# Decoder layer: self-attention, cross-attention and routed experts in float32

A Trainium2 kernel in raw Bass, and a series of changes to it. Each change is traced through the code, then its result is given.

The kernel runs three blocks in turn: self-attention over groups of four batches and eight 128-column chunks, cross-attention over 32 batches, and routed experts over 32 tiles of 128 slots. In each block the sync, gpsimd, tensor, scalar and vector engines run their own software-pipelined loops, so one position of a loop handles different stages of neighbouring chunks, batches or tiles. Matrix products land in PSUM banks, the scalar and vector engines evacuate them, and many operands are split into a high and a low float32r part. Most two-slot buffers are indexed by chunk, group, batch or tile parity. Every hand-over is ordered by a semaphore that counts finished stages, and a consumer waits for the count of its own chunk, group, batch or tile.

## The inputs

The reference program's inputs, by name, type and shape:

~~~text
x: float32 [32, 100, 256]
ctx_1024: float32 [32, 361, 256]
mask_BxS2_bk0: bool [32, 361]
L0_attn_WQ: float32 [16, 256, 64]
L0_attn_WK: float32 [16, 256, 64]
L0_attn_WV_down: float32 [16, 256, 64]
L0_attn_WV_up: float32 [16, 64, 256]
L0_xattn_q_w: float32 [256, 256]
L0_xattn_q_b: float32 [256]
L0_xattn_kv_w: float32 [256, 512]
L0_xattn_kv_b: float32 [512]
L0_xattn_proj_w: float32 [256, 256]
L0_xattn_proj_b: float32 [256]
L0_ffn_router_w: float32 [8, 256]
L0_ffn_gate_w: float32 [8, 704, 256]
L0_ffn_up_w: float32 [8, 704, 256]
L0_ffn_down_w: float32 [8, 256, 704]
~~~

## The kernel

This version passes the check below. Parts that the changes do not touch are left out, as marked.

~~~python
from contextlib import ExitStack
from math import prod
import concourse.bass as bass
from concourse import mybir
F32 = mybir.dt.float32
F32R = mybir.dt.float32r
U8 = mybir.dt.uint8
U32 = mybir.dt.uint32
I32 = mybir.dt.int32
ALU = mybir.AluOpType
ACT = mybir.ActivationFunctionType
AX_X = mybir.AxisListType.X
B, S, E = 32, 100, 256
KE = E // 128
EPS = 1e-5
N1, D1 = 16, 64
C1 = N1 * D1 // 128
GB = 4
G1 = B // GB
GS = GB * S
BELOW = -3.0e38
N2, D2 = 16, 16
S2 = 361
PARTS = [(0, 5), (5, 5), (10, 6)]
PR = 96
MASK_ROW, MAX_ROW = 96, 97
CTX = [(0, 121), (121, 120), (241, 120)]
TILES = [(p, S * h0 + w * i, w) for p, (h0, n) in enumerate(PARTS)
         for w in [S * n // (4 if n == 5 else 5)] for i in range(S * n // w)]
RUNS = [(0, 0, 500), (1, 500, 500), (2, 1000, 300), (2, 1300, 300)]
MASKED = -2.0 ** 100
X, FF = 8, 704
FC = -(-FF // 128)
QF = FF // 2
SLOTS = 128
NT = (B * S + X * (SLOTS - 1)) // SLOTS
CT = B * S // SLOTS
def wait(eng, sem, value):
    if isinstance(value, int) and value <= 0:
        return
    eng.wait_ge(sem, value)
def self_attention(nc, io, mem):
    take, take_more = mem["gate_up"], mem["down"]
    raw = lambda t: t.bitcast(F32)
    with ExitStack() as ctx:
        sb = lambda name, shape, dt=F32: ctx.enter_context(nc.sbuf_tensor(name, shape, dt))
        sem = lambda name: ctx.enter_context(nc.semaphore(name))
        bank = [ctx.enter_context(nc.psum_tensor(f"a_bank{i}", [128, 512], F32)) for i in range(8)]
# ... lines 49 to 91 left out
        def schedule(stages):
# ... lines 93 to 100 left out
            return positions
        def run(eng, stages):
            positions = schedule(stages)
            positions(0, 0, first=True)
            positions(1, 1)
            with eng.Fori(1, G1 // 2) as pair:
                for u in range(2):
                    positions(2 * pair + u, u)
            positions(G1, 0, last=True)
        block = ctx.enter_context(nc.Block())
        @block.sync
        def _(sp):
# ... lines 113 to 118 left out
            sp.dma_start(below[:, :], io["below"]).then_inc(consts_in, 16)
            sp.dma_start(ident[:, :], io["ident"]).then_inc(consts_in, 16)
            sp.dma_start(w[2], io["wv"]).then_inc(w_in[2], 16)
            sp.dma_start(wu, io["wu"]).then_inc(wu_in, 16)
# ... lines 123 to 139 left out
        def _(pe):
            def project(i, ps, c, u):
                cols = slice(128 * c, 128 * c + 128)
                for j, (half, x) in enumerate(((w_hi[i], x_hi), (w_lo[i], x_hi), (w_hi[i], x_lo))):
                    for k in range(KE):
                        last = pe.matmul(ps[:, 0:GS], half[:, k, cols], x[:, u, k, :],
                                         start=(j == k == 0), stop=(j == 2 and k == KE - 1))
                return last
# ... lines 148 to 155 left out
            def score(g, c, n, u):
                pe.wait_ge(q_evac, n + 1)
                pe.wait_ge(k_evac, n + 1)
                for i in range(2):
# ... lines 160 to 189 left out
        def _(act):
            def evacuate(g, c, n, u):
                act.wait_ge(q_ready, n + 1)
                wait(act, scores_ready, 2 * n - 2)
                for h in range(2):
                    rows = slice(64 * h, 64 * h + 64)
                    last = act.activation(q_blk[rows, c % 2, :, h, :], q_ps[rows, 0:GS].rearrange("p (b s) -> p b s", b=GB),
                                          ACT.Copy, scale=D1 ** -0.5)
                last.then_inc(q_evac, 1)
                act.wait_ge(k_ready, n + 1)
                act.activation(kT[:, c % 2, :], k_ps[:, 0:GS], ACT.Copy).then_inc(k_evac, 1)
            def exps(g, c, n, u):
                wait(act, diag_ready, n - 1)
                wait(act, share_ready, n - 1)
                for i in range(2):
                    act.wait_ge(max_ready, 2 * n + 1 + i)
                    for b in range(GB):
                        last = act.activation(probs[:, c % 2, i, b, :], scores[:, c % 2, i, b, :], ACT.Exp,
                                              bias=neg_max[:, c % 2, i, b:b + 1],
                                              accum_out=total[:, c % 2, i, b:b + 1])
                last.then_inc(exp_done, 1)
            def share_copy(g, c, n, u):
                act.wait_ge(shareT_ready, n + 1)
                wait(act, v_scaled, n - 1)
                act.activation(shareT[:, c % 2, :], share_ps[:, 0:GS], ACT.Copy, scale=1.0 / N1).then_inc(shareT_evac, 1)
            def tokens_hi(g, u):
                act.wait_ge(xT_in, 16 * g + 16)
                wait(act, v_ready, C1 * (g - 1))
                act.activation(x_hi[:, u], x_raw, ACT.Copy).then_inc(x_hi_made, 1)
            def next_tokens_hi(g, c, n, u):
                if c == 4:
                    tokens_hi(g + 1, 1 - u)
            tokens_hi(0, 0)
            for i in range(3):
                act.wait_ge(w_in[i], 16)
                act.activation(w_hi[i][:, :, :], w[i], ACT.Copy).then_inc(w_hi_made, 1)
            act.wait_ge(half_set, 2)
            run(act, [(0, evacuate), (2, exps), (4, share_copy), (0, next_tokens_hi)])
        @block.gpsimd
        def _(pool):
            def pick(g, c, n, u):
                pool.wait_ge(exp_done, n + 1)
                wait(pool, sums_ready, n - 1)
                eye = ident[0:S, 0:S].unsqueeze(1).to_broadcast([S, 2 * GB, S])
                pool.tensor_tensor(diag[:, c % 2].rearrange("s i b t -> s (i b) t"),
                                   probs[:, c % 2].rearrange("s i b t -> s (i b) t"), eye, ALU.mult).then_inc(diag_ready, 1)
            def inverse_root(g, c, n, u):
                if c == C1 - 1:
                    pool.wait_ge(var_ready, g + 1)
                    pool.tensor_tensor(rstd[:, :], veps[:, :], half[:, :], ALU.pow).then_inc(rstd_ready, 1)
            pool.memset(half[:, :], -0.5).then_inc(half_set, 1)
            pool.wait_ge(half_set, 1)
            pool.memset(q_blk[:, :, :, :, :], 0.0).then_inc(half_set, 1)
            pool.wait_ge(consts_in, 32)
            run(pool, [(2, pick), (7, inverse_root)])
        @block.vector
        def _(dve):
            def mask(g, c, n, u):
                for i in range(2):
                    dve.wait_ge(scores_ready, 2 * n + 1 + i)
# ... lines 250 to 259 left out
                for i in range(2):
                    dve.wait_ge(masked, 2 * n + 1 + i)
                    dve.tensor_reduce(neg_max[:, c % 2, i], scores[:, c % 2, i], AX_X, ALU.max,
                                      negate=True).then_inc(max_ready, 1)
            def shares(g, c, n, u):
                dve.wait_ge(diag_ready, n + 1)
                wait(dve, share_ready, n)
# ... lines 267 to 271 left out
                dve.tensor_tensor(share[:, c % 2].rearrange("s b (h d) -> s (b h) d", h=2), wide(top), wide(inv),
                                  ALU.mult).then_inc(share_ready, 1)
            def scale_values(g, c, n, u):
                dve.wait_ge(shareT_evac, n + 1)
                dve.wait_ge(v_ready, n + 1)
                wait(dve, delta_steps, n - 1)
                dve.tensor_tensor(vT[:, c % 2, :], v_ps[:, 0:GS], shareT[:, c % 2, :], ALU.mult).then_inc(v_scaled, 1)
            def add_up(g, c, n, u):
                if c < C1 - 1:
                    return
                dve.wait_ge(delta_steps, C1 * g + C1)
                dve.wait_ge(x_in, 16 * g + 16)
                wait(dve, x1_out, 16 * g)
                for b in range(GB):
                    dve.scalar_tensor_tensor(out=y[:, b, :], in0=x_nat[:, b, :], scalar=2.0,
                                             in1=delta_ps[b // 2][0:S, E * (b % 2):E * (b % 2) + E],
                                             op0=ALU.mult, op1=ALU.add).then_inc(added, 1)
            def statistics(g, c, n, u):
                if c < C1 - 1:
                    return
                for b in range(GB):
                    dve.wait_ge(added, GB * g + b + 1)
                    dve.bn_stats(stats[:, b, :], y[:, b, :]).then_inc(stats_done, 1)
                dve.wait_ge(stats_done, 2 * GB * g + GB)
                dve.memset(pause[:, :], 0.0)
                for b in range(GB):
                    dve.bn_aggr(mv[:, b, :], stats[:, b, :]).then_inc(stats_done, 1)
                dve.wait_ge(stats_done, 2 * GB * g + 2 * GB)
                dve.tensor_scalar(veps[:, :], mv[:, :, 1], EPS, None, ALU.add).then_inc(var_ready, 1)
            def normalize(g, c, n, u):
                if c < C1 - 1:
                    return
                dve.wait_ge(rstd_ready, g + 1)
                for b in range(GB):
                    last = dve.tensor_scalar(y[:, b, :], y[:, b, :], mv[:, b, 0:1], rstd[:, b:b + 1],
                                             ALU.subtract, ALU.mult)
                last.then_inc(x1_ready, 1)
            def tokens_lo(g, u):
                dve.wait_ge(x_hi_made, g + 1)
                wait(dve, v_ready, C1 * (g - 1))
                dve.tensor_tensor(x_lo[:, u], x_raw, raw(x_hi[:, u]), ALU.subtract).then_inc(x_split, 1)
            def next_tokens_lo(g, c, n, u):
                if c == 5:
                    tokens_lo(g + 1, 1 - u)
            tokens_lo(0, 0)
            for i in range(3):
                dve.wait_ge(w_hi_made, i + 1)
                dve.tensor_tensor(w_lo[i][:, :, :], w[i], raw(w_hi[i][:, :, :]), ALU.subtract).then_inc(w_split, 1)
            dve.wait_ge(consts_in, 32)
            run(dve, [(7, add_up), (5, scale_values), (1, mask), (3, shares), (7, statistics), (8, normalize), (0, next_tokens_lo)])
def cross_attention(nc, io, mem):
    wq, wp, oh = mem["q_w"], mem["p_w"], mem["choice"]
    with ExitStack() as ctx:
        SC = S2 + S2 % 2
        raw = lambda t: t.bitcast(F32)
        sb = lambda name, shape, dt=F32: ctx.enter_context(nc.sbuf_tensor(name, shape, dt))
        sem = lambda name: ctx.enter_context(nc.semaphore(name))
        bank = [ctx.enter_context(nc.psum_tensor(f"b_bank{i}", [128, 512], F32)) for i in range(8)]
# ... lines 330 to 379 left out
        x2T_ready, x2T_evac, logits_ready, picked = (sem(n) for n in (
            "b_x2T_ready", "b_x2T_evac", "b_logits_ready", "b_picked"))
        def run(eng, position):
            for b in range(4):
                position(b, b % 2)
            with eng.Fori(2, B // 2 - 1) as pair:
                for p in range(2):
                    position(2 * pair + p, p)
            for b in range(B - 2, B + 2):
                position(b, b % 2)
        def live(b):
            return not isinstance(b, int) or 0 <= b < B
        def slot(b, p):
            return b - p + 2
        ROWS = ((v[:, :, :, :, :], 0.0), (v[:, :, :, :, D2:D2 + 1], 1.0), (raw(k_hi[PR:PR + 2, :, :, :]), 1.0),
                (raw(k_lo[PR:PR + 2, :, :, :]), 0.0), (raw(q_hi[PR:PR + 2, :, :]), 1.0),
                (raw(q_lo[PR:PR + 2, :, :]), 0.0), (half[:, :], -0.5), (zeros, 0.0),
                (zeros[:, E:E + 1], float(B * S)))
        passes = lambda hi_a, lo_a, hi_b, lo_b: ((hi_a, hi_b), (lo_a, hi_b), (hi_a, lo_b))
        block = ctx.enter_context(nc.Block())
        @block.sync
        def _(sp):
            for dst, src in ((ident[:, :], io["ident"]), (q_bias[:, :], io["q_b"]), (k_bias[:, :], io["k_b"]),
# ... lines 403 to 405 left out
                sp.dma_start(dst, src).then_inc(consts_in, 16)
            sp.dma_start(mask_u8[:, :], io["mask"]).then_inc(mask_read, 16)
            sp.wait_ge(mask_made, 2)
            sp.dma_start(io["mask_f"], mask_f[:, :]).then_inc(mask_out, 16)
            sp.wait_ge(mask_out, 16)
            sp.wait_ge(ones_set, len(ROWS))
            def load(b, p):
                if not live(b):
                    return
                wait(sp, x1T_ready, b - 1)
                sp.dma_start(x1_nat[:, p, :], io["x1"][bass.ds(b * S, S), :]).then_inc(x1_in[p], 16)
                wait(sp, shifted_ready, 12 * (b - 1))
                for part in range(3):
                    sp.dma_start(raw(k_hi[MASK_ROW:MASK_ROW + 1, p, part, :]), io["mask_f"][bass.ds(b, 1), :]).then_inc(mask_in[p], 16)
            def load_context(b):
                if live(b):
                    wait(sp, c_split, b)
                    sp.dma_start(c_T, io["ctxT"][bass.ds(b, 1)].rearrange("a p k s -> (a p) k s")).then_inc(ctx_in, 16)
            def fetch(b):
                sp.dma_start(mem["gate_up"][:, bass.ds(b * FF, 2 * FF)], io["gate_up"][bass.ds(b * 64, 128), :])\
                  .then_inc(mem["gate_up_in"], 16)
            def position(b, p):
                if live(b) and p == 0 and not (isinstance(b, int) and b == 2 * (X * KE - 1)):
                    fetch(b)
                if live(b - 1):
                    wait(sp, added, b - 1)
                    sp.dma_start(x1_res[:, :], io["x1"][bass.ds((b - 1) * S, S), :]).then_inc(res_in, 16)
                if live(b - 2):
                    sp.wait_ge(x2_ready, b - 1)
                    sp.dma_start(io["x2"][bass.ds((b - 2) * S, S), :], y[:, p, :]).then_inc(x2_out[p], 16)
                load(b + 1, 1 - p)
                if live(b):
                    for i, (q, m) in enumerate(((q_hi, max_hi), (q_lo, max_lo))):
                        sp.wait_ge((max_hi_made, maxT_evac)[i], 2 * b + 2)
                        sp.dma_start(raw(q[MAX_ROW:MAX_ROW + 1, p, 0:1000]).rearrange("o (t w) -> o t w", t=8),
                                     raw(m[0:8, 0, 0:125])).then_inc(max_in[p], 16)
                        sp.dma_start(raw(q[MAX_ROW:MAX_ROW + 1, p, 1000:1600]).rearrange("o (t w) -> o t w", t=5),
                                     raw(m[0:5, 1, 0:120])).then_inc(max_in[p], 16)
                load_context(b + 2)
            load(0, 0)
# ... lines 446 to 454 left out
        def _(pool):
            for n, (rows, value) in enumerate(ROWS):
                pool.memset(rows, value).then_inc(ones_set, 1)
                pool.wait_ge(ones_set, n + 1)
            pool.wait_ge(consts_in, 16 * 12)
            def position(b, p):
                if live(b):
                    wait(pool, shifted_ready, 12 * (b - 1))
                for i, (blk, q) in enumerate(((q_hi, qT_hi), (q_lo, qT_lo))):
                    if live(b):
                        pool.wait_ge(q_split, 2 * b + i + 1)
                        for part, (h0, n) in enumerate(PARTS):
                            cols = blk[0:PR, p, S * h0:S * (h0 + n)].rearrange("r (h s) -> r h s", h=n)
                            pool.tensor_tensor(cols, raw(q[:, part, :]).unsqueeze(1).to_broadcast([PR, n, S]),
                                               block_of[:, h0:h0 + n].unsqueeze(2).to_broadcast([PR, n, S]),
                                               ALU.mult).then_inc(blk_ready, 1)
                    if i == 0 and live(b - 2):
                        pool.wait_ge(var_ready, b - 1)
                        pool.tensor_tensor(rstd[:, :], veps[:, :], half[:, :], ALU.pow).then_inc(rstd_ready, 1)
            run(pool, position)
        @block.tensor
        def _(pe):
            pe.wait_ge(consts_in, 16 * 12)
            pe.wait_ge(ones_set, len(ROWS))
            pe.wait_ge(w_split, 2)
            def turn_x1(b, p):
                pe.wait_ge(x1_in[p], 8 * slot(b, p))
                wait(pe, q_evac, b)
                for k in range(KE):
                    last = pe.transpose(front_ps[:, S * k:S * k + S], x1_nat[:, p, 128 * k:128 * k + 128], ident[0:S, 0:S])
                last.then_inc(x1T_ready, 1)
            def front(b, p):
                pe.wait_ge(c_split, b + 1)
                wait(pe, max_done, 13 * b)
                for part in range(3):
                    for i, (w, c) in enumerate(passes(wk_hi, wk_lo, c_hi, c_lo)):
                        for k in range(KE):
                            last = pe.matmul(stream_ps[part][0:PR, 0:SC], w[:, k, PR * part:PR * part + PR], c[:, p, k, :],
                                             start=(i == k == 0), stop=(i == 2 and k == KE - 1))
                    last.then_inc(k_ready, 1)
                pe.wait_ge(x1T_evac, b + 1)
                for part in range(3):
                    for k in range(KE):
                        last = pe.matmul(front_ps[0:PR, S * (2 + part):S * (3 + part)], wq[:, k, PR * part:PR * part + PR],
                                         x1_T[:, k, :], start=(k == 0), stop=(k == KE - 1))
                last.then_inc(q_ready, 1)
            def values(b, p):
                for i, (c0, n) in enumerate(CTX):
# ... lines 503 to 508 left out
            def rows(b, p, t):
                part, col, w = TILES[t]
                if t == 0:
                    pe.wait_ge(k_evac, 3 * b + 3)
                    pe.wait_ge(mask_in[p], 24 * slot(b, p))
                pe.wait_ge(blk_ready, 6 * b + part + 1)
                if t < 3:
                    pe.wait_ge(v_evac, 3 * b + t + 1)
                else:
                    pe.wait_ge(max_done, 13 * b + t - 2)
                pe.matmul(stream_ps[t % 3][0:w, 0:SC], q_hi[0:MASK_ROW + 1, p, col:col + w],
                          k_hi[0:MASK_ROW + 1, p, part, :], start=True, stop=True).then_inc(score_ready, 1)
            def maxima(b, p):
                pe.wait_ge(max_done, 13 * b + 13)
                wait(pe, o_evac, b)
                pe.transpose(o_ps[0:8, 0:125], neg_max[0:125, 0:8], ident[0:125, 0:125])
                pe.transpose(o_ps[0:5, 128:248], neg_max[0:120, 8:13], ident[0:120, 0:120]).then_inc(maxT_ready, 1)
            def shifted(b, p, r, j):
                part, col, w = RUNS[r]
                c0, n = CTX[j]
                if r == j == 0:
                    pe.wait_ge(max_in[p], 32 * slot(b, p))
                    pe.wait_ge(blk_ready, 6 * b + 6)
                e = 3 * r + j
                wait(pe, exp_done, 12 * b + e - 1)
                for i, (k, q) in enumerate(passes(k_hi, k_lo, q_hi, q_lo)):
                    last = pe.matmul(exp_ps[e % 2][0:n, 0:w], k[0:MAX_ROW + 1, p, part, c0:c0 + n],
                                     q[0:MAX_ROW + 1, p, col:col + w], start=(i == 0), stop=(i == 2))
                last.then_inc(shifted_ready, 1)
            def attend(b, p, quad):
                pe.wait_ge(exp_done, 12 * b + 3 * quad + 3)
                if quad == 0:
                    pe.wait_ge(v_evac, 3 * b + 3)
                    pe.wait_ge(maxT_evac, 2 * b + 2)
                for j, (c0, n) in enumerate(CTX):
                    for q in range(4):
                        h = 4 * quad + q
                        last = pe.matmul(o_ps[32 * q:32 * q + 32, S * quad:S * quad + S], v[0:n, p, j, h, :],
                                         probs[0:n, j, S * h:S * h + S], start=(j == 0), stop=(j == 2),
                                         tile_position=(0, 32 * q))
                if quad == 3:
                    last.then_inc(o_ready, 1)
            def sums(b):
                pe.wait_ge(o_evac, b + 1)
                wait(pe, picked, 4 * (b - 1) + 2)
                pe.matmul(misc_ps[:, 0:4 * S], sum_of[:, :], o_raw, start=True, stop=True).then_inc(sums_ready, 1)
            def project(b):
                pe.wait_ge(o_normed, b + 1)
                for quad in range(4):
                    last = pe.matmul(misc_ps[0:S, 0:E], o_T[:, S * quad:S * quad + S], wp[:, quad, :],
                                     start=(quad == 0), stop=(quad == 3))
                last.then_inc(y_ready, 1)
# ... lines 561 to 567 left out
                for k in range(KE):
                    last = pe.matmul(misc_ps[0:S, 0:X], x2_T[:, k, :], router[:, k, :], start=(k == 0), stop=(k == KE - 1))
                last.then_inc(logits_ready, 1)
            def position(b, p):
                now, then, old = live(b), live(b - 1), live(b - 2)
                if now:
                    front(b, p)
                if old:
                    project(b - 2)
                if now:
                    values(b, p)
                for r in range(4):
                    for j in range(3):
                        if then:
                            shifted(b - 1, 1 - p, r, j)
                        if now and 3 * r + j >= 1:
                            rows(b, p, 3 * r + j - 1)
                    if then and r >= 1:
                        attend(b - 1, 1 - p, r - 1)
                    if old and r == 1:
                        turn(b - 2, p)
                    if old and r == 2:
                        route(b - 2)
                if now:
                    rows(b, p, 11)
                    rows(b, p, 12)
                if then:
                    attend(b - 1, 1 - p, 3)
                if live(b + 1):
                    turn_x1(b + 1, 1 - p)
                if now:
                    maxima(b, p)
                if then:
                    sums(b - 1)
            turn_x1(0, 0)
            run(pe, position)
        @block.scalar
        def _(act):
            def exps(b, r):
                part, col, w = RUNS[r]
                for j, (c0, n) in enumerate(CTX):
                    e = 3 * r + j
                    act.wait_ge(shifted_ready, 12 * b + e + 1)
                    act.activation(probs[0:n, j, col:col + w], exp_ps[e % 2][0:n, 0:w], ACT.Exp).then_inc(exp_done, 1)
            def position(b, p):
                now, then, old = live(b), live(b - 1), live(b - 2)
                if now:
                    wait(act, shifted_ready, 12 * (b - 1))
                    for part in range(3):
                        act.wait_ge(k_ready, 3 * b + part + 1)
                        act.activation(k_hi[0:PR, p, part, :], stream_ps[part][0:PR, 0:SC], ACT.Identity,
                                       bias=k_bias[:, part:part + 1]).then_inc(k_hi_made, 1)
                if then:
                    wait(act, o_ready, b - 1)
                    exps(b - 1, 0)
                    exps(b - 1, 1)
                context_hi(b + 1, 1 - p)
                if old:
                    act.wait_ge(x2T_ready, b - 1)
                    wait(act, logits_ready, b - 2)
                    act.activation(x2_T[:, :, :], misc_ps[:, 0:KE * S].rearrange("p (k s) -> p k s", k=KE),
                                   ACT.Copy).then_inc(x2T_evac, 1)
                if then:
                    exps(b - 1, 2)
                    exps(b - 1, 3)
                    act.wait_ge(o_ready, b)
                    wait(act, o_normed, b - 1)
                    act.activation(o_raw, o_ps[:, 0:4 * S], ACT.Copy).then_inc(o_evac, 1)
                if now:
                    act.wait_ge(maxT_ready, b + 1)
                    if live(b - 1):
                        act.wait_ge(max_in[1 - p], 32 * slot(b - 1, 1 - p))
                    act.activation(max_hi[0:8, 0, 0:125], o_ps[0:8, 0:125], ACT.Copy).then_inc(max_hi_made, 1)
                    act.activation(max_hi[0:5, 1, 0:120], o_ps[0:5, 128:248], ACT.Copy).then_inc(max_hi_made, 1)
                x1_turned(b + 1)
            def x1_turned(b):
                if live(b):
                    act.wait_ge(x1T_ready, b + 1)
                    wait(act, q_ready, b)
                    act.activation(x1_T[:, :, :], front_ps[:, 0:KE * S].rearrange("p (k s) -> p k s", k=KE),
                                   ACT.Copy).then_inc(x1T_evac, 1)
            def context_hi(b, p):
                if live(b):
                    act.wait_ge(ctx_in, 16 * b + 16)
                    wait(act, v_ready, 3 * (b - 1))
                    act.activation(c_hi[:, p], c_T, ACT.Copy).then_inc(c_hi_made, 1)
            act.wait_ge(consts_in, 16 * 12)
            act.activation(wk_hi[:, :, :], mem["k_w"], ACT.Copy).then_inc(w_hi_made, 1)
            act.activation(wv_hi[:, :, :], mem["v_w"], ACT.Copy).then_inc(w_hi_made, 1)
            context_hi(0, 0)
            x1_turned(0)
            run(act, position)
        @block.vector
        def _(dve):
            dve.wait_ge(mask_read, 16)
            dve.memset(mask_f[:, S2:SC], MASKED).then_inc(mask_made, 1)
            dve.tensor_scalar(mask_f[:, 0:S2], mask_u8[:, :], MASKED, None, ALU.mult).then_inc(mask_made, 1)
            dve.wait_ge(consts_in, 16 * 12)
            dve.wait_ge(ones_set, len(ROWS))
            for i, (lo, hi, w) in enumerate(((wk_lo, wk_hi, mem["k_w"]), (wv_lo, wv_hi, mem["v_w"]))):
                dve.wait_ge(w_hi_made, i + 1)
                dve.tensor_tensor(lo[:, :, :], w, raw(hi[:, :, :]), ALU.subtract).then_inc(w_split, 1)
            def context_lo(b, p):
                if live(b):
                    dve.wait_ge(c_hi_made, b + 1)
                    wait(dve, v_ready, 3 * (b - 1))
                    dve.tensor_tensor(c_lo[:, p], c_T, raw(c_hi[:, p]), ALU.subtract).then_inc(c_split, 1)
            def keys_lo(b, p):
                wait(dve, shifted_ready, 12 * (b - 1))
                for part in range(3):
                    dve.wait_ge(k_hi_made, 3 * b + part + 1)
                    dve.scalar_tensor_tensor(out=k_lo[0:PR, p, part, :], in0=stream_ps[part][0:PR, 0:SC],
                                             scalar=k_bias[:, part:part + 1], in1=raw(k_hi[0:PR, p, part, :]),
                                             op0=ALU.add, op1=ALU.subtract).then_inc(k_evac, 1)
            def queries(b):
                dve.wait_ge(q_ready, b + 1)
                wait(dve, q_split, 2 * b)
                dve.tensor_tensor(q_T, front_ps[0:PR, 2 * S:5 * S].rearrange("r (t s) -> r t s", t=3),
                                  q_bias[:, :].unsqueeze(2).to_broadcast([PR, 3, S]), ALU.add).then_inc(q_evac, 1)
                dve.wait_ge(q_evac, b + 1)
                wait(dve, blk_ready, 6 * b)
                dve.tensor_copy(qT_hi[:, :, :], q_T).then_inc(q_split, 1)
                dve.wait_ge(q_split, 2 * b + 1)
                dve.tensor_tensor(qT_lo[:, :, :], q_T, raw(qT_hi[:, :, :]), ALU.subtract).then_inc(q_split, 1)
            def maxima_lo(b, p):
                dve.wait_ge(max_hi_made, 2 * b + 2)
                if live(b - 1):
                    dve.wait_ge(max_in[1 - p], 32 * slot(b - 1, 1 - p))
                dve.tensor_tensor(max_lo[0:5, 1, 0:120], o_ps[0:5, 128:248], raw(max_hi[0:5, 1, 0:120]),
                                  ALU.subtract).then_inc(maxT_evac, 1)
                dve.tensor_tensor(max_lo[0:8, 0, 0:125], o_ps[0:8, 0:125], raw(max_hi[0:8, 0, 0:125]),
                                  ALU.subtract).then_inc(maxT_evac, 1)
            def normalize(b, p):
                dve.wait_ge(rstd_ready, b + 1)
                dve.tensor_scalar(y[:, p, :], y[:, p, :], mv[:, p, 0:1], rstd[:, 0:1],
                                  ALU.subtract, ALU.mult).then_inc(x2_ready, 1)
            def pick(b):
# ... lines 705 to 723 left out
            def maxima(b, t0, t1):
                if t0 == 0:
                    wait(dve, maxT_ready, b)
                for t in range(t0, t1):
                    w = TILES[t][2]
                    dve.wait_ge(score_ready, 13 * b + t + 1)
                    dve.tensor_reduce(neg_max[0:w, t:t + 1], stream_ps[t % 3][0:w, 0:S2], AX_X, ALU.max,
                                      negate=True).then_inc(max_done, 1)
            def divide(b):
                dve.wait_ge(sums_ready, b + 1)
                wait(dve, o_normed, b)
                dve.reciprocal(inv, misc_ps[:, 0:4 * S]).then_inc(inv_ready, 1)
                dve.wait_ge(inv_ready, b + 1)
                wait(dve, y_ready, b)
                dve.tensor_tensor(o_T, o_raw, inv, ALU.mult).then_inc(o_normed, 1)
            def add_up(b, p):
                dve.wait_ge(y_ready, b + 1)
                dve.wait_ge(res_in, 16 * (b + 1))
# ... lines 742 to 749 left out
                dve.memset(pause[:, :], 0.0)
                dve.bn_aggr(mv[:, p, :], stats[:, :]).then_inc(stats_done, 1)
                dve.wait_ge(stats_done, 2 * b + 2)
                dve.tensor_scalar(veps[:, :], mv[:, p, 1:2], EPS, None, ALU.add).then_inc(var_ready, 1)
            def position(b, p):
                now, then, old = live(b), live(b - 1), live(b - 2)
                if now:
                    keys_lo(b, p)
                    queries(b)
                if old:
                    add_up(b - 2, p)
                if now:
                    biased(b, p)
                    maxima(b, 0, 2)
                if old:
                    normalize(b - 2, p)
                if now:
                    maxima(b, 2, 6)
                context_lo(b + 1, 1 - p)
                if now:
                    maxima(b, 6, 9)
                if old:
                    pick(b - 2)
                if now:
                    maxima(b, 9, 13)
                    maxima_lo(b, p)
                if then:
                    divide(b - 1)
            context_lo(0, 0)
            run(dve, position)
def experts(nc, io, mem):
    gu, dn, oh, gu_in = mem["gate_up"], mem["down"], mem["choice"], mem["gate_up_in"]
    with ExitStack() as ctx:
        sb = lambda name, shape, dt=F32: ctx.enter_context(nc.sbuf_tensor(name, shape, dt))
        sem = lambda name: ctx.enter_context(nc.semaphore(name))
        bank = [ctx.enter_context(nc.psum_tensor(f"c_bank{i}", [128, 512], F32)) for i in range(8)]
# ... lines 786 to 821 left out
        added, stats_done, var_ready, rstd_ready, out_ready = (sem(n) for n in (
            "c_added", "c_stats_done", "c_var_ready", "c_rstd_ready", "c_out_ready"))
        def run(eng, position):
            for j in range(4):
                position(j, j % 4)
            with eng.Fori(1, NT // 4 - 1) as four:
                for q in range(4):
                    position(4 * four + q, q)
            for j in range(NT - 4, NT + 2):
                position(j, j % 4)
        def live(j):
            return not isinstance(j, int) or 0 <= j < NT
        block = ctx.enter_context(nc.Block())
        @block.sync
        def _(sp):
            for dst, src in ((earlier[:, :], io["earlier"]), (ones[:, :], io["ones"]), (full[:, :], io["full"]),
                             (tile_no[:, :], io["tile_no"]), (ident[:, :], io["ident"])):
                sp.dma_start(dst, src).then_inc(consts_in, 16)
            sp.dma_start(number[:, :], io["number"]).then_inc(consts_in, 16)
            for i in range(4):
                of = slice(B // 4 * i, B // 4 * (i + 1))
                sp.dma_start(x2[:, of, 0:E], io["x2"].rearrange("(b s) e -> s b e", s=S)[:, of]).then_inc(x2_in[i], 16)
            gu_last = gu[:, X - 1, KE - 1, :]
            sp.dma_start(gu_last, io["gate_up"][(X * KE - 1) * 128:, :]).then_inc(gu_in, 16)
            for x in range(X):
                sp.dma_start(dn[:, x], io["down"][x]).then_inc(dn_in, 16)
            def load(j, q):
                if live(j):
                    wait(sp, added, j - 3)
                    sp.dma_start(x_tile[:, q, :], io["sorted"][bass.ds(j * SLOTS, SLOTS), :]).then_inc(tile_in[q], 16)
            def position(j, q):
                load(j + 2, (q + 2) % 4)
            sp.wait_ge(scattered, 16 * B)
            for j in range(2):
                load(j, j)
            run(sp, position)
            for p in range(2):
                sp.wait_ge(out_out[p], 16 * (NT // 2))
        @block.gpsimd
        def _(pool):
            pool.memset(half[:, :], -0.5).then_inc(half_set, 1)
            pool.wait_ge(half_set, 1)
            pool.memset(h_T[FF - 128 * (FC - 1):, FC - 1, :], 0.0).then_inc(half_set, 1)
            pool.wait_ge(slots_ready, 1)
            pool.wait_ge(numbered, 1)
            for b in range(B):
                if b % (B // 4) == 0:
                    pool.wait_ge(x2_in[b // (B // 4)], 16)
                pool.indirect_dma_start(out=io["sorted"], out_offset=bass.IndirectOffsetOnAxis(ap=slot_of[:, b:b + 1], axis=0),
                                        in_=x2[:, b, :], in_offset=None).then_inc(scattered, 16)
            pool.wait_ge(half_set, 2)
            def position(j, q):
                p = q % 2
                if live(j - 2):
                    pool.wait_ge(out_ready, j - 1)
                if live(j - 1):
                    pool.wait_ge(var_ready, j)
                    pool.tensor_tensor(rstd[:, 1 - p:2 - p], veps[:, :], half[:, :], ALU.pow).then_inc(rstd_ready, 1)
                if live(j - 2):
                    pool.indirect_dma_start(out=io["out"].rearrange("b s e -> (b s) e"),
                                            out_offset=bass.IndirectOffsetOnAxis(ap=token[:, p:p + 1], axis=0),
                                            in_=y[:, p, :], in_offset=None, bounds_check=B * S - 1,
                                            oob_is_err=False).then_inc(out_out[p], 16)
            run(pool, position)
        @block.tensor
# ... lines 887 to 929 left out
            def position(j, q):
                p = q % 2
                if live(j - 1):
                    turn_hidden(j - 1, 1 - p)
                if live(j):
                    gate_up(j, p)
                if live(j + 1):
                    turn(j + 1, (q + 1) % 4)
                if live(j - 1):
                    down(j - 1, 1 - p)
# ... lines 940 to 946 left out
        def _(act):
            def turned_tile(j, p):
                act.wait_ge(xT_ready, j + 1)
                wait(act, up_ready, 2 * (j - 1))
                act.activation(x_T[:, p].rearrange("p k s -> p (k s)"), xT_ps[:, 0:KE * SLOTS], ACT.Copy).then_inc(xT_evac, 1)
            def position(j, q):
                p = q % 2
                if live(j - 1):
                    act.wait_ge(hT_ready, j)
                    wait(act, y_ready, j - 1)
                    act.activation(h_T[:, 4, :], hT_ps[1][:, 0:SLOTS], ACT.Copy).then_inc(hT_evac_b, 1)
                    act.activation(h_T[0:FF - 640, 5, :], hT_ps[1][0:FF - 640, SLOTS:2 * SLOTS], ACT.Copy).then_inc(hT_evac_b, 1)
                if live(j):
                    for h in range(2):
                        act.wait_ge(gate_ready, 2 * j + h + 1)
                        wait(act, gated, 2 * (j - 1) + h + 1)
                        act.activation(gate[:, h, :], gate_ps[h][:, 0:QF], ACT.Silu).then_inc(silu_done, 1)
                if live(j + 1):
                    turned_tile(j + 1, 1 - p)
            turned_tile(0, 0)
            run(act, position)
        @block.vector
        def _(dve):
            steps = [0]
            def then(instruction):
                steps[0] += 1
                instruction.then_inc(math, 1)
                dve.wait_ge(math, steps[0])
# ... lines 975 to 1007 left out
            dve.tensor_copy(slot_of[:, :], slot_f[:, :]).then_inc(slots_ready, 1)
            def add_up(j, q):
                p = q % 2
                dve.wait_ge(y_ready, j + 1)
# ... lines 1012 to 1021 left out
                dve.wait_ge(stats_done, 2 * j + 2)
                wait(dve, rstd_ready, j)
                dve.tensor_scalar(veps[:, :], mv[:, p, 1:2], EPS, None, ALU.add).then_inc(var_ready, 1)
            def normalize(j, p):
                dve.wait_ge(rstd_ready, j + 1)
                dve.tensor_scalar(y[:, p, :], y[:, p, :], mv[:, p, 0:1], rstd[:, p:p + 1],
                                  ALU.subtract, ALU.mult).then_inc(out_ready, 1)
            def position(j, q):
                p = q % 2
                if live(j - 1):
                    dve.wait_ge(hT_ready, j)
                    wait(dve, y_ready, j - 1)
                    dve.tensor_copy(h_T[:, 0:4, :].rearrange("p c s -> p (c s)"), hT_ps[0][:, 0:4 * SLOTS]).then_inc(hT_evac_a, 1)
                if live(j - 2):
                    normalize(j - 2, p)
                if live(j):
                    wait(dve, hT_ready, j - 1)
                    for h in range(2):
                        dve.wait_ge(silu_done, 2 * j + h + 1)
                        dve.wait_ge(up_ready, 2 * j + h + 1)
                        dve.tensor_tensor(hidden[:, p, QF * h:QF * h + QF], gate[:, h, :], up_ps[h][:, 0:QF],
                                          ALU.mult).then_inc(gated, 1)
                if live(j - 1):
                    add_up(j - 1, (q - 1) % 4)
            run(dve, position)
def decoder_layer(nc, io, phases="abc"):
    with ExitStack() as ctx:
        gu = ctx.enter_context(nc.sbuf_tensor("gate_up", [128, X, KE, 2 * FF], F32))
        dn = ctx.enter_context(nc.sbuf_tensor("down", [128, X, FC, E], F32))
        choice = ctx.enter_context(nc.sbuf_tensor("choice", [S, B, X], F32))
        gate_up_in = ctx.enter_context(nc.semaphore("gate_up_in"))
        for name, rows, cols in (("x1", B * S, E), ("x2", B * S, E), ("mask_f", B, S2 + S2 % 2),
                                 ("sorted", NT * SLOTS, E + 1)):
            if name not in io:
                io[name] = nc.dram_tensor(name, (rows, cols), F32).ap()
# ... lines 1057 to 1076 left out
        if "b" in phases:
            SC = S2 + S2 % 2
# ... lines 1079 to 1088 left out
def _constants(np):
# ... lines 1090 to 1097 left out
    return {
        "ident": np.eye(128, dtype=np.float32), "below": np.tril(ones, -1), "earlier": np.triu(ones, 1), "ones": ones,
        "block_of": block_of, "sum_of": sum_of, "rank": np.tile((X - np.arange(X, dtype=np.float32)) / (2 * X), (S, 1)),
        "full": np.tile(SLOTS * np.arange(CT, dtype=np.float32), (S, 1)), "tile_no": np.arange(NT, dtype=np.float32)[None],
# ... lines 1102 to 1131 left out
def kernel(**inputs):
# ... lines 1133 to 1138 left out
    for name, a in {**_arrays(_np, given), **_constants(_np)}.items():
        a = arrays[f"in_{name}"] = _np.ascontiguousarray(a)
        io[name] = nc.dram_tensor(f"in_{name}", a.shape, mybir.dt.from_np(a.dtype), kind="ExternalInput").ap()
    io["out"] = nc.dram_tensor("out_0", (B, S, E), F32, kind="ExternalOutput").ap()
# ... lines 1143 to 1146 left out
~~~

## The check

Each version is built for the chip and then run in the instruction-level simulator with its race detector on. The run must end, and the outputs must be finite and agree with the reference within bounds. A version can fail by a data race (a PSUM bank conflict among them), a semaphore race, a deadlock, NaN or inf, wrong values, a read of memory that it has not written, or a refusal by the build. The simulator fills memory that was never written with NaN and refuses most reads of bytes that still belong to an earlier tile.

## Change 1, to the kernel above

~~~diff
--- before.py
+++ after.py
@@ -217,7 +217,7 @@
                 wait(act, v_ready, C1 * (g - 1))
                 act.activation(x_hi[:, u], x_raw, ACT.Copy).then_inc(x_hi_made, 1)
             def next_tokens_hi(g, c, n, u):
-                if c == 4:
+                if c == 5:
                     tokens_hi(g + 1, 1 - u)
             tokens_hi(0, 0)
             for i in range(3):
@@ -477,13 +477,12 @@
             pe.wait_ge(consts_in, 16 * 12)
             pe.wait_ge(ones_set, len(ROWS))
             pe.wait_ge(w_split, 2)
-            def turn_x1(b, p):
+            def front(b, p):
                 pe.wait_ge(x1_in[p], 8 * slot(b, p))
                 wait(pe, q_evac, b)
                 for k in range(KE):
                     last = pe.transpose(front_ps[:, S * k:S * k + S], x1_nat[:, p, 128 * k:128 * k + 128], ident[0:S, 0:S])
                 last.then_inc(x1T_ready, 1)
-            def front(b, p):
                 pe.wait_ge(c_split, b + 1)
                 wait(pe, max_done, 13 * b)
                 for part in range(3):
@@ -593,13 +592,10 @@
                     rows(b, p, 12)
                 if then:
                     attend(b - 1, 1 - p, 3)
-                if live(b + 1):
-                    turn_x1(b + 1, 1 - p)
                 if now:
                     maxima(b, p)
                 if then:
                     sums(b - 1)
-            turn_x1(0, 0)
             run(pe, position)
         @block.scalar
         def _(act):
@@ -612,6 +608,10 @@
             def position(b, p):
                 now, then, old = live(b), live(b - 1), live(b - 2)
                 if now:
+                    act.wait_ge(x1T_ready, b + 1)
+                    wait(act, q_ready, b)
+                    act.activation(x1_T[:, :, :], front_ps[:, 0:KE * S].rearrange("p (k s) -> p k s", k=KE),
+                                   ACT.Copy).then_inc(x1T_evac, 1)
                     wait(act, shifted_ready, 12 * (b - 1))
                     for part in range(3):
                         act.wait_ge(k_ready, 3 * b + part + 1)
@@ -639,13 +639,6 @@
                         act.wait_ge(max_in[1 - p], 32 * slot(b - 1, 1 - p))
                     act.activation(max_hi[0:8, 0, 0:125], o_ps[0:8, 0:125], ACT.Copy).then_inc(max_hi_made, 1)
                     act.activation(max_hi[0:5, 1, 0:120], o_ps[0:5, 128:248], ACT.Copy).then_inc(max_hi_made, 1)
-                x1_turned(b + 1)
-            def x1_turned(b):
-                if live(b):
-                    act.wait_ge(x1T_ready, b + 1)
-                    wait(act, q_ready, b)
-                    act.activation(x1_T[:, :, :], front_ps[:, 0:KE * S].rearrange("p (k s) -> p k s", k=KE),
-                                   ACT.Copy).then_inc(x1T_evac, 1)
             def context_hi(b, p):
                 if live(b):
                     act.wait_ge(ctx_in, 16 * b + 16)
@@ -655,7 +648,6 @@
             act.activation(wk_hi[:, :, :], mem["k_w"], ACT.Copy).then_inc(w_hi_made, 1)
             act.activation(wv_hi[:, :, :], mem["v_w"], ACT.Copy).then_inc(w_hi_made, 1)
             context_hi(0, 0)
-            x1_turned(0)
             run(act, position)
         @block.vector
         def _(dve):
~~~

The change moves self-attention's next_tokens_hi from c == 4 to c == 5 and, in cross-attention, puts the x1 transposes at the start of front and their copy into x1_T at the head of the scalar position. Two things are to be checked: whether tokens_lo's wait on x_hi_made can always be met, and whether x1T_ready, x1T_evac, q_ready and q_evac order every use of front_ps and x1_T.

The number paired with a stage is how many chunks it trails. Scalar and vector both reach `c == 5` at position 8g + 5, where `tokens_lo` comes last and awaits `x_hi_made` g + 2. Ahead of `tokens_hi`, `exps` of chunk 8g + 3 awaits `max_ready` 16g + 8 and `share_ready` 8g + 2, and `share_copy` of 8g + 1 awaits `v_scaled` 8g. The vector engine raises all three in position 8g + 4, where `scale_values` has also passed `v_ready` 8g, the count `tokens_hi` needs. So the wait is met.

In `front` the transposes wait for `q_evac` b, so the previous queries have been read, and raise `x1T_ready` to b + 1. Scalar's copy awaits that and `q_ready` b, so the matmuls of b - 1 are done with `x1_T`. The query matmuls await `x1T_evac` b + 1 before they write `front_ps`, and vector reads after `q_ready` b + 1. Before the copy, scalar's last need of PE is `maxT_ready` b from `maxima(b - 1)`, which PE issued one position earlier. Every use is ordered and no circle closes.

Verdict: it passes the check.

Result: the version passed the check.

## Change 2, to the kernel above

~~~diff
--- before.py
+++ after.py
@@ -391,6 +391,7 @@
             return not isinstance(b, int) or 0 <= b < B
         def slot(b, p):
             return b - p + 2
+        maxT_ps = front_ps[0:8, 2 * S:2 * S + 125], front_ps[0:5, 2 * S + 128:2 * S + 248]
         ROWS = ((v[:, :, :, :, :], 0.0), (v[:, :, :, :, D2:D2 + 1], 1.0), (raw(k_hi[PR:PR + 2, :, :, :]), 1.0),
                 (raw(k_lo[PR:PR + 2, :, :, :]), 0.0), (raw(q_hi[PR:PR + 2, :, :]), 1.0),
                 (raw(q_lo[PR:PR + 2, :, :]), 0.0), (half[:, :], -0.5), (zeros, 0.0),
@@ -483,16 +484,18 @@
                 for k in range(KE):
                     last = pe.transpose(front_ps[:, S * k:S * k + S], x1_nat[:, p, 128 * k:128 * k + 128], ident[0:S, 0:S])
                 last.then_inc(x1T_ready, 1)
-            def front(b, p):
-                pe.wait_ge(c_split, b + 1)
-                wait(pe, max_done, 13 * b)
-                for part in range(3):
-                    for i, (w, c) in enumerate(passes(wk_hi, wk_lo, c_hi, c_lo)):
-                        for k in range(KE):
-                            last = pe.matmul(stream_ps[part][0:PR, 0:SC], w[:, k, PR * part:PR * part + PR], c[:, p, k, :],
-                                             start=(i == k == 0), stop=(i == 2 and k == KE - 1))
-                    last.then_inc(k_ready, 1)
+            def keys(b, p, part):
+                if part == 0:
+                    pe.wait_ge(c_split, b + 1)
+                    wait(pe, max_done, 13 * b)
+                for i, (w, c) in enumerate(passes(wk_hi, wk_lo, c_hi, c_lo)):
+                    for k in range(KE):
+                        last = pe.matmul(stream_ps[part][0:PR, 0:SC], w[:, k, PR * part:PR * part + PR], c[:, p, k, :],
+                                         start=(i == k == 0), stop=(i == 2 and k == KE - 1))
+                last.then_inc(k_ready, 1)
+            def queries(b):
                 pe.wait_ge(x1T_evac, b + 1)
+                wait(pe, maxT_evac, 2 * b)
                 for part in range(3):
                     for k in range(KE):
                         last = pe.matmul(front_ps[0:PR, S * (2 + part):S * (3 + part)], wq[:, k, PR * part:PR * part + PR],
@@ -520,9 +523,9 @@
                           k_hi[0:MASK_ROW + 1, p, part, :], start=True, stop=True).then_inc(score_ready, 1)
             def maxima(b, p):
                 pe.wait_ge(max_done, 13 * b + 13)
-                wait(pe, o_evac, b)
-                pe.transpose(o_ps[0:8, 0:125], neg_max[0:125, 0:8], ident[0:125, 0:125])
-                pe.transpose(o_ps[0:5, 128:248], neg_max[0:120, 8:13], ident[0:120, 0:120]).then_inc(maxT_ready, 1)
+                pe.wait_ge(q_evac, b + 1)
+                pe.transpose(maxT_ps[0], neg_max[0:125, 0:8], ident[0:125, 0:125])
+                pe.transpose(maxT_ps[1], neg_max[0:120, 8:13], ident[0:120, 0:120]).then_inc(maxT_ready, 1)
             def shifted(b, p, r, j):
                 part, col, w = RUNS[r]
                 c0, n = CTX[j]
@@ -539,7 +542,7 @@
                 pe.wait_ge(exp_done, 12 * b + 3 * quad + 3)
                 if quad == 0:
                     pe.wait_ge(v_evac, 3 * b + 3)
-                    pe.wait_ge(maxT_evac, 2 * b + 2)
+                    wait(pe, o_evac, b)
                 for j, (c0, n) in enumerate(CTX):
                     for q in range(4):
                         h = 4 * quad + q
@@ -571,7 +574,13 @@
             def position(b, p):
                 now, then, old = live(b), live(b - 1), live(b - 2)
                 if now:
-                    front(b, p)
+                    keys(b, p, 0)
+                if old:
+                    sums(b - 2)
+                if now:
+                    keys(b, p, 1)
+                    keys(b, p, 2)
+                    queries(b)
                 if old:
                     project(b - 2)
                 if now:
@@ -597,8 +606,6 @@
                     turn_x1(b + 1, 1 - p)
                 if now:
                     maxima(b, p)
-                if then:
-                    sums(b - 1)
             turn_x1(0, 0)
             run(pe, position)
         @block.scalar
@@ -637,8 +644,8 @@
                     act.wait_ge(maxT_ready, b + 1)
                     if live(b - 1):
                         act.wait_ge(max_in[1 - p], 32 * slot(b - 1, 1 - p))
-                    act.activation(max_hi[0:8, 0, 0:125], o_ps[0:8, 0:125], ACT.Copy).then_inc(max_hi_made, 1)
-                    act.activation(max_hi[0:5, 1, 0:120], o_ps[0:5, 128:248], ACT.Copy).then_inc(max_hi_made, 1)
+                    act.activation(max_hi[0:8, 0, 0:125], maxT_ps[0], ACT.Copy).then_inc(max_hi_made, 1)
+                    act.activation(max_hi[0:5, 1, 0:120], maxT_ps[1], ACT.Copy).then_inc(max_hi_made, 1)
                 x1_turned(b + 1)
             def x1_turned(b):
                 if live(b):
@@ -693,9 +700,9 @@
                 dve.wait_ge(max_hi_made, 2 * b + 2)
                 if live(b - 1):
                     dve.wait_ge(max_in[1 - p], 32 * slot(b - 1, 1 - p))
-                dve.tensor_tensor(max_lo[0:5, 1, 0:120], o_ps[0:5, 128:248], raw(max_hi[0:5, 1, 0:120]),
+                dve.tensor_tensor(max_lo[0:5, 1, 0:120], maxT_ps[1], raw(max_hi[0:5, 1, 0:120]),
                                   ALU.subtract).then_inc(maxT_evac, 1)
-                dve.tensor_tensor(max_lo[0:8, 0, 0:125], o_ps[0:8, 0:125], raw(max_hi[0:8, 0, 0:125]),
+                dve.tensor_tensor(max_lo[0:8, 0, 0:125], maxT_ps[0], raw(max_hi[0:8, 0, 0:125]),
                                   ALU.subtract).then_inc(maxT_evac, 1)
             def normalize(b, p):
                 dve.wait_ge(rstd_ready, b + 1)
@@ -753,6 +760,8 @@
                 dve.tensor_scalar(veps[:, :], mv[:, p, 1:2], EPS, None, ALU.add).then_inc(var_ready, 1)
             def position(b, p):
                 now, then, old = live(b), live(b - 1), live(b - 2)
+                if old:
+                    divide(b - 2)
                 if now:
                     keys_lo(b, p)
                     queries(b)
@@ -773,8 +782,6 @@
                 if now:
                     maxima(b, 9, 13)
                     maxima_lo(b, p)
-                if then:
-                    divide(b - 1)
             context_lo(0, 0)
             run(dve, position)
 def experts(nc, io, mem):
~~~

The change puts the transposed maxima in front_ps instead of o_ps, splits front into keys and queries, and moves sums and divide into the following position. Two things are to be checked: whether maxT_ps stays intact in front_ps until max_hi and max_lo are made, and whether sums, divide and project still find misc_ps and o_raw holding their own batch with every wait reachable.

`maxT_ps` lies within columns 200 to 447 of `front_ps` on partitions 0 to 7; the x1 transposes use columns 0 to 199. All 500 columns are 2,000 bytes, within one 2 KiB bank. In position b scalar makes `max_hi`, raises `max_hi_made` to 2b + 2 and goes straight to `x1_turned(b + 1)`, which reads `front_ps[:, 0:KE * S]`. Its waits, `x1T_ready` b + 2 and `q_ready` b + 1, are PE counts that already hold. The same `max_hi_made` releases vector's `maxima_lo`, which reads `maxT_ps` and awaits no `x1T_evac`. The bytes stay intact, since `queries` awaits `maxT_evac`. But scalar and vector read one bank and quadrant unordered, and the Trainium skill's PSUM page counts two such reads as a collision that returns wrong data.

`sums(b - 2)` awaits `o_evac` b - 1, raised in scalar position b - 1. `project(b - 2)` awaits `o_normed` b - 1 from `divide(b - 2)`, and so does the next write of `o_raw`. That place holds; the unordered reads of `front_ps` are the race, from position 0 on.

Verdict: it fails with a data race.

Result: the version failed with a data race.

~~~text
PsumBankConflict: PSUM bank conflict (core 0): DVE READ(b_bank0) and the earlier Activation READ(b_bank0) both use PSUM bank 0, partitions 0-31, and nothing orders them: the earlier instruction is Activation instruction #791 and engine DVE is only synchronized with Activation instructions through #790. Two engines may not access one 2048-byte PSUM bank within the same 32-partition quadrant at the same time, reads included and whether or not their bytes overlap (here partitions 0-127 on Activation and 0-4 on DVE): the bank is one single-ported RAM per partition and the hardware does not arbitrate. On trn2 the NEFF runs to completion and NRT reports TRAINIUM_NC_ERROR_TYPE_PSUM_COLLISION (NRT_EXEC_COMPLETED_WITH_ERR, code 1004), a colliding read can return corrupted data and a colliding Activation or DVE write is mostly dropped; measured for every pairing of a PE write, an Activation read or write and a DVE read or write in one block, clean across quadrants and across banks. Order the two with a semaphore wait, or put them on different banks. (neuron-cc's scheduler fences such pairs, in a pass concourse does not run; Tile serializes the accesses to each PSUM bank.)
[cut]
~~~

## Change 3, on top of change 1

~~~diff
--- before.py
+++ after.py
@@ -217,7 +217,7 @@
                 wait(act, v_ready, C1 * (g - 1))
                 act.activation(x_hi[:, u], x_raw, ACT.Copy).then_inc(x_hi_made, 1)
             def next_tokens_hi(g, c, n, u):
-                if c == 5:
+                if c == 4:
                     tokens_hi(g + 1, 1 - u)
             tokens_hi(0, 0)
             for i in range(3):
~~~

The change returns next_tokens_hi in self-attention from c == 5 to c == 4, leaving the cross-attention order as it is. Two things are to be checked: whether tokens_hi's v_ready wait covers the last project that reads the x_hi half being overwritten, and whether the xT_in and v_ready counts it awaits can arrive without work the scalar engine issues later.

At `c == 4` of group g, `tokens_hi(g + 1, 1 - u)` overwrites the half of `x_hi` that group g - 1 used. Its wait becomes `v_ready` 8g. `scale_values` awaits `v_ready` n + 1 for chunk n, so 8g stands for chunk 8g - 1, the eighth value projection of group g - 1. Queries and keys are counted separately: `evacuate`, first in this scalar position, has awaited `q_ready` and `k_ready` 8g + 5, past chunk 8g - 1. All three projections have left the half.

The value projection of chunk 8g - 1 needs `v_ps` free, which is `v_scaled` 8g - 1. `share_copy` of chunk 8g, listed before `next_tokens_hi`, awaits that very count. It comes from `scale_values` of chunk 8g - 2, fed by the `share_copy` two positions back. `xT_in` counts loads of `x_raw`; the previous contents were read by `tokens_hi(g)` and `tokens_lo(g)`, called during group g - 1 or before the loop. Both counts rest on scalar work that is already issued.

Verdict: it passes the check.

Result: the version passed the check.

## Change 4, to the kernel above

~~~diff
--- before.py
+++ after.py
@@ -391,6 +391,7 @@
             return not isinstance(b, int) or 0 <= b < B
         def slot(b, p):
             return b - p + 2
+        maxT_ps = front_ps[0:8, 2 * S:2 * S + 125], front_ps[0:5, 2 * S + 128:2 * S + 248]
         ROWS = ((v[:, :, :, :, :], 0.0), (v[:, :, :, :, D2:D2 + 1], 1.0), (raw(k_hi[PR:PR + 2, :, :, :]), 1.0),
                 (raw(k_lo[PR:PR + 2, :, :, :]), 0.0), (raw(q_hi[PR:PR + 2, :, :]), 1.0),
                 (raw(q_lo[PR:PR + 2, :, :]), 0.0), (half[:, :], -0.5), (zeros, 0.0),
@@ -483,16 +484,18 @@
                 for k in range(KE):
                     last = pe.transpose(front_ps[:, S * k:S * k + S], x1_nat[:, p, 128 * k:128 * k + 128], ident[0:S, 0:S])
                 last.then_inc(x1T_ready, 1)
-            def front(b, p):
-                pe.wait_ge(c_split, b + 1)
-                wait(pe, max_done, 13 * b)
-                for part in range(3):
-                    for i, (w, c) in enumerate(passes(wk_hi, wk_lo, c_hi, c_lo)):
-                        for k in range(KE):
-                            last = pe.matmul(stream_ps[part][0:PR, 0:SC], w[:, k, PR * part:PR * part + PR], c[:, p, k, :],
-                                             start=(i == k == 0), stop=(i == 2 and k == KE - 1))
-                    last.then_inc(k_ready, 1)
+            def keys(b, p, part):
+                if part == 0:
+                    pe.wait_ge(c_split, b + 1)
+                    wait(pe, max_done, 13 * b)
+                for i, (w, c) in enumerate(passes(wk_hi, wk_lo, c_hi, c_lo)):
+                    for k in range(KE):
+                        last = pe.matmul(stream_ps[part][0:PR, 0:SC], w[:, k, PR * part:PR * part + PR], c[:, p, k, :],
+                                         start=(i == k == 0), stop=(i == 2 and k == KE - 1))
+                last.then_inc(k_ready, 1)
+            def queries(b):
                 pe.wait_ge(x1T_evac, b + 1)
+                wait(pe, maxT_evac, 2 * b)
                 for part in range(3):
                     for k in range(KE):
                         last = pe.matmul(front_ps[0:PR, S * (2 + part):S * (3 + part)], wq[:, k, PR * part:PR * part + PR],
@@ -520,9 +523,9 @@
                           k_hi[0:MASK_ROW + 1, p, part, :], start=True, stop=True).then_inc(score_ready, 1)
             def maxima(b, p):
                 pe.wait_ge(max_done, 13 * b + 13)
-                wait(pe, o_evac, b)
-                pe.transpose(o_ps[0:8, 0:125], neg_max[0:125, 0:8], ident[0:125, 0:125])
-                pe.transpose(o_ps[0:5, 128:248], neg_max[0:120, 8:13], ident[0:120, 0:120]).then_inc(maxT_ready, 1)
+                pe.wait_ge(q_evac, b + 1)
+                pe.transpose(maxT_ps[0], neg_max[0:125, 0:8], ident[0:125, 0:125])
+                pe.transpose(maxT_ps[1], neg_max[0:120, 8:13], ident[0:120, 0:120]).then_inc(maxT_ready, 1)
             def shifted(b, p, r, j):
                 part, col, w = RUNS[r]
                 c0, n = CTX[j]
@@ -539,7 +542,7 @@
                 pe.wait_ge(exp_done, 12 * b + 3 * quad + 3)
                 if quad == 0:
                     pe.wait_ge(v_evac, 3 * b + 3)
-                    pe.wait_ge(maxT_evac, 2 * b + 2)
+                    wait(pe, o_evac, b)
                 for j, (c0, n) in enumerate(CTX):
                     for q in range(4):
                         h = 4 * quad + q
@@ -571,7 +574,13 @@
             def position(b, p):
                 now, then, old = live(b), live(b - 1), live(b - 2)
                 if now:
-                    front(b, p)
+                    keys(b, p, 0)
+                if old:
+                    sums(b - 2)
+                if now:
+                    keys(b, p, 1)
+                    keys(b, p, 2)
+                    queries(b)
                 if old:
                     project(b - 2)
                 if now:
@@ -597,8 +606,6 @@
                     turn_x1(b + 1, 1 - p)
                 if now:
                     maxima(b, p)
-                if then:
-                    sums(b - 1)
             turn_x1(0, 0)
             run(pe, position)
         @block.scalar
@@ -630,6 +637,8 @@
                 if then:
                     exps(b - 1, 2)
                     exps(b - 1, 3)
+                x1_turned(b + 1)
+                if then:
                     act.wait_ge(o_ready, b)
                     wait(act, o_normed, b - 1)
                     act.activation(o_raw, o_ps[:, 0:4 * S], ACT.Copy).then_inc(o_evac, 1)
@@ -637,8 +646,8 @@
                     act.wait_ge(maxT_ready, b + 1)
                     if live(b - 1):
                         act.wait_ge(max_in[1 - p], 32 * slot(b - 1, 1 - p))
-                    act.activation(max_hi[0:8, 0, 0:125], o_ps[0:8, 0:125], ACT.Copy).then_inc(max_hi_made, 1)
-                    act.activation(max_hi[0:5, 1, 0:120], o_ps[0:5, 128:248], ACT.Copy).then_inc(max_hi_made, 1)
+                    act.activation(max_hi[0:8, 0, 0:125], maxT_ps[0], ACT.Copy).then_inc(max_hi_made, 1)
+                    act.activation(max_hi[0:5, 1, 0:120], maxT_ps[1], ACT.Copy).then_inc(max_hi_made, 1)
                 x1_turned(b + 1)
             def x1_turned(b):
                 if live(b):
@@ -693,9 +702,9 @@
                 dve.wait_ge(max_hi_made, 2 * b + 2)
                 if live(b - 1):
                     dve.wait_ge(max_in[1 - p], 32 * slot(b - 1, 1 - p))
-                dve.tensor_tensor(max_lo[0:5, 1, 0:120], o_ps[0:5, 128:248], raw(max_hi[0:5, 1, 0:120]),
+                dve.tensor_tensor(max_lo[0:5, 1, 0:120], maxT_ps[1], raw(max_hi[0:5, 1, 0:120]),
                                   ALU.subtract).then_inc(maxT_evac, 1)
-                dve.tensor_tensor(max_lo[0:8, 0, 0:125], o_ps[0:8, 0:125], raw(max_hi[0:8, 0, 0:125]),
+                dve.tensor_tensor(max_lo[0:8, 0, 0:125], maxT_ps[0], raw(max_hi[0:8, 0, 0:125]),
                                   ALU.subtract).then_inc(maxT_evac, 1)
             def normalize(b, p):
                 dve.wait_ge(rstd_ready, b + 1)
@@ -753,6 +762,8 @@
                 dve.tensor_scalar(veps[:, :], mv[:, p, 1:2], EPS, None, ALU.add).then_inc(var_ready, 1)
             def position(b, p):
                 now, then, old = live(b), live(b - 1), live(b - 2)
+                if old:
+                    divide(b - 2)
                 if now:
                     keys_lo(b, p)
                     queries(b)
@@ -773,8 +784,6 @@
                 if now:
                     maxima(b, 9, 13)
                     maxima_lo(b, p)
-                if then:
-                    divide(b - 1)
             context_lo(0, 0)
             run(dve, position)
 def experts(nc, io, mem):
~~~

The change places the transposed maxima in front_ps, splits front into keys and queries, moves sums and divide one position later, and adds an x1_turned(b + 1) call ahead of the o_ready wait. Two things are to be checked: whether maxT_ps survives in front_ps until its readers finish, and whether each x1T_evac count that queries awaits guarantees its batch's x1_T, unwritten while being read.

PE issues `turn_x1(b + 1, 1 - p)` and then `maxima(b, p)`. The two transposes into `maxT_ps` await `max_done` 13b + 13 and `q_evac` b + 1, both raised by the vector engine. Scalar's first `x1_turned(b + 1)` is released by `x1T_ready` b + 2, raised just before `maxima`, and reads `front_ps[:, 0:KE * S]` on all partitions. No line makes `maxima` wait for that copy's `x1T_evac`. So in position 0 PE can write within columns 200 to 447 on partitions 0 to 7 while scalar reads columns 0 to 199. The bytes differ, but bank and quadrant are shared, and the Trainium skill's PSUM page makes that a collision with corrupted reads.

`x1T_evac` now rises twice per position: 1 from `x1_turned(0)`, then 2 and 3 in position 0. `queries(1)` awaits only 2, so the repeated copy can write `x1_T` under its matmuls, and `queries(2)` awaits 3, a count batch 1 supplies. This second fault is met later, because the repeated call stands behind `max_hi`, which awaits the colliding transposes.

Verdict: it fails with a data race.

Result: the version failed with a data race.

~~~text
PsumBankConflict: PSUM bank conflict (core 0): Activation READ(b_bank0) and the earlier PE WRITE(b_bank0) both use PSUM bank 0, partitions 0-31, and nothing orders them: the earlier instruction is PE instruction #1981 and engine Activation is only synchronized with PE instructions through #1979. Two engines may not access one 2048-byte PSUM bank within the same 32-partition quadrant at the same time, reads included and whether or not their bytes overlap (here partitions 0-4 on PE and 0-127 on Activation): the bank is one single-ported RAM per partition and the hardware does not arbitrate. On trn2 the NEFF runs to completion and NRT reports TRAINIUM_NC_ERROR_TYPE_PSUM_COLLISION (NRT_EXEC_COMPLETED_WITH_ERR, code 1004), a colliding read can return corrupted data and a colliding Activation or DVE write is mostly dropped; measured for every pairing of a PE write, an Activation read or write and a DVE read or write in one block, clean across quadrants and across banks. Order the two with a semaphore wait, or put them on different banks. (neuron-cc's scheduler fences such pairs, in a pass concourse does not run; Tile serializes the accesses to each PSUM bank.)
[cut]
~~~

## Change 5, on top of change 1

This one passes the check and is taken as given; a later change starts from it.

~~~diff
--- before.py
+++ after.py
@@ -286,9 +286,6 @@
                     dve.scalar_tensor_tensor(out=y[:, b, :], in0=x_nat[:, b, :], scalar=2.0,
                                              in1=delta_ps[b // 2][0:S, E * (b % 2):E * (b % 2) + E],
                                              op0=ALU.mult, op1=ALU.add).then_inc(added, 1)
-            def statistics(g, c, n, u):
-                if c < C1 - 1:
-                    return
                 for b in range(GB):
                     dve.wait_ge(added, GB * g + b + 1)
                     dve.bn_stats(stats[:, b, :], y[:, b, :]).then_inc(stats_done, 1)
@@ -318,7 +315,7 @@
                 dve.wait_ge(w_hi_made, i + 1)
                 dve.tensor_tensor(w_lo[i][:, :, :], w[i], raw(w_hi[i][:, :, :]), ALU.subtract).then_inc(w_split, 1)
             dve.wait_ge(consts_in, 32)
-            run(dve, [(7, add_up), (5, scale_values), (1, mask), (3, shares), (7, statistics), (8, normalize), (0, next_tokens_lo)])
+            run(dve, [(0, next_tokens_lo), (5, scale_values), (1, mask), (3, shares), (7, add_up), (8, normalize)])
 def cross_attention(nc, io, mem):
     wq, wp, oh = mem["q_w"], mem["p_w"], mem["choice"]
     with ExitStack() as ctx:
~~~

## Change 6, on top of change 5

~~~diff
--- before.py
+++ after.py
@@ -217,7 +217,7 @@
                 wait(act, v_ready, C1 * (g - 1))
                 act.activation(x_hi[:, u], x_raw, ACT.Copy).then_inc(x_hi_made, 1)
             def next_tokens_hi(g, c, n, u):
-                if c == 5:
+                if c == 4:
                     tokens_hi(g + 1, 1 - u)
             tokens_hi(0, 0)
             for i in range(3):
@@ -861,12 +861,13 @@
             pool.wait_ge(half_set, 2)
             def position(j, q):
                 p = q % 2
+                if live(j - 1):
+                    pool.wait_ge(var_ready, j)
+                    if live(j - 3):
+                        pool.wait_ge(out_ready, j - 2)
+                    pool.tensor_tensor(rstd[:, 1 - p:2 - p], veps[:, :], half[:, :], ALU.pow).then_inc(rstd_ready, 1)
                 if live(j - 2):
                     pool.wait_ge(out_ready, j - 1)
-                if live(j - 1):
-                    pool.wait_ge(var_ready, j)
-                    pool.tensor_tensor(rstd[:, 1 - p:2 - p], veps[:, :], half[:, :], ALU.pow).then_inc(rstd_ready, 1)
-                if live(j - 2):
                     pool.indirect_dma_start(out=io["out"].rearrange("b s e -> (b s) e"),
                                             out_offset=bass.IndirectOffsetOnAxis(ap=token[:, p:p + 1], axis=0),
                                             in_=y[:, p, :], in_offset=None, bounds_check=B * S - 1,
~~~

The change returns next_tokens_hi to c == 4 and, in experts, computes rstd before the out_ready wait of the output scatter, with its own wait for out_ready j - 2. Two things are to be checked: whether x_hi_made reaches the count tokens_lo awaits at the head of its vector position, and whether normalize has finished with the rstd column that the pow overwrites.

`tokens_lo` opens vector position 8g + 5 and awaits `x_hi_made` g + 2, which scalar raises at the end of position 8g + 4. Before that, `exps` of chunk 8g + 2 awaits `max_ready` 16g + 6 and `share_ready` 8g + 1, and `share_copy` of chunk 8g awaits `v_scaled` 8g - 1. `mask`, `shares` and `scale_values` raise these in vector position 8g + 3. `tokens_hi` awaits `v_ready` 8g, which `scale_values` of chunk 8g - 1 has already passed in vector position 8g + 4. Nothing is asked of position 8g + 5 itself.

In `experts`, the pow for tile j - 1 writes `rstd[:, 1 - p:2 - p]`. `normalize` of tile t reads the column of t's parity and raises `out_ready` to t + 1, so the last reader of this column is tile j - 3, at count j - 2. `pool.wait_ge(out_ready, j - 2)` covers it. At j = 1 and 2 `live(j - 3)` is false, and each column is being written for the first time. Vector runs `normalize(j - 2, p)` before the `add_up` that raises `var_ready` to j, so both waits are met.

Verdict: it passes the check.

Result: the version passed the check.

## Change 7, on top of change 3

~~~diff
--- before.py
+++ after.py
@@ -864,12 +864,13 @@
             pool.wait_ge(half_set, 2)
             def position(j, q):
                 p = q % 2
+                if live(j - 1):
+                    pool.wait_ge(var_ready, j)
+                    if live(j - 3):
+                        pool.wait_ge(out_ready, j - 2)
+                    pool.tensor_tensor(rstd[:, 1 - p:2 - p], veps[:, :], half[:, :], ALU.pow).then_inc(rstd_ready, 1)
                 if live(j - 2):
                     pool.wait_ge(out_ready, j - 1)
-                if live(j - 1):
-                    pool.wait_ge(var_ready, j)
-                    pool.tensor_tensor(rstd[:, 1 - p:2 - p], veps[:, :], half[:, :], ALU.pow).then_inc(rstd_ready, 1)
-                if live(j - 2):
                     pool.indirect_dma_start(out=io["out"].rearrange("b s e -> (b s) e"),
                                             out_offset=bass.IndirectOffsetOnAxis(ap=token[:, p:p + 1], axis=0),
                                             in_=y[:, p, :], in_offset=None, bounds_check=B * S - 1,
~~~

The change makes the pool engine in experts compute rstd for tile j - 1 before the out_ready wait and scatter of tile j - 2, with its own wait for out_ready j - 2. Two things are to be checked: whether var_ready can reach j without the scatter now issued after it, and whether out_ready j - 2 covers the last normalize that reads the rstd column being written.

Vector position j runs `normalize(j - 2, p)` and then `add_up` of tile j - 1, which raises `var_ready` to j. `normalize` awaits `rstd_ready` j - 1, and so does the `veps` write in `add_up`; the pow of pool position j - 1 supplies that count. Tile j - 1 uses half 1 - p of `y`, while the scatter now issued after the pow reads `y[:, p, :]`. The scatter that last read half 1 - p was for tile j - 3 and left in pool position j - 1. So `var_ready` reaches j without the postponed scatter, and `out_ready` j - 1, which that scatter awaits, is raised by the earlier `normalize`.

The pow writes `rstd[:, 1 - p:2 - p]`. Columns alternate by tile parity, so the previous reader is `normalize` of tile j - 3. It raises `out_ready` to j - 2, the value in `pool.wait_ge(out_ready, j - 2)`. `live(j - 3)` drops the wait only at j = 1 and 2, when tiles 0 and 1 fill fresh columns; at j = 3 it asks for 1, tile 0's count. The column is always free.

Verdict: it passes the check.

Result: the version passed the check.
